# Cross-attention followed by a routed mixture-of-experts feed-forward layer

A Trainium2 kernel in raw Bass, and a series of changes to it. Each change is traced through the code, then its result is given.

The kernel handles the batches in chunks of two and, for each chunk, runs one slot per expert, the shared expert included, so NX slots per chunk and NX * C in all. In slot n the scalar engine applies `expert_silu`, the vector engine forms `act[:, n % 4, :]`, and the tensor engine's `down` for an expert, placed two or three slots later by `downs_in`, adds its product into `OUT_B`. For the experts in `DIVIDED`, the scalar engine copies `act` into `act_head`, the vector engine stores the difference in `act_rest`, both with three buffers, and `down` multiplies the parts separately. Attention, layer norms and routing of other chunks are placed into the slots by per-engine tables. Engines are ordered only by counting semaphores such as `act_sb`, `act_head_sb`, `act_rest_sb` and `y_ps`.

## The inputs

The reference program's inputs, by name, type and shape:

~~~text
x: float32 [8, 256, 128]
ctx_768: float32 [8, 256, 96]
L0_xattn_Wq: float32 [128, 128]
L0_xattn_Wk: float32 [128, 96]
L0_xattn_Wv: float32 [128, 96]
L0_xattn_Wo: float32 [128, 128]
L0_ffn_gate_w: float32 [128, 8]
L0_ffn_gate_b: float32 [8]
L0_ffn_sw1: float32 [1, 128, 256]
L0_ffn_sb1: float32 [1, 256]
L0_ffn_sw2: float32 [1, 128, 128]
L0_ffn_sb2: float32 [1, 128]
L0_ffn_rw1: float32 [8, 128, 256]
L0_ffn_rb1: float32 [8, 256]
L0_ffn_rw2: float32 [8, 128, 128]
L0_ffn_rb2: float32 [8, 128]
~~~

## The kernel

This version passes the check below. Parts that the changes do not touch are left out, as marked.

~~~python
from contextlib import ExitStack
import concourse.bass as bass
from concourse import mybir
F32 = mybir.dt.float32
F32R = mybir.dt.float32r
ALU = mybir.AluOpType
ACT = mybir.ActivationFunctionType
X = mybir.AxisListType.X
P = 128
EPS = 1e-5
TINY = 2.0 ** -125
def xattn_moe_kernel(nc, x, ctx, wq, wk, wv, wo, gate_w, gate_b, sw1, sb1, sw2, sb2, rw1, rb1, rw2, rb2, out):
    B, S, D = x.shape
    DC = ctx.shape[2]
    E = rw1.shape[0]
    NX = E + 1
    FF = rw2.shape[1]
    IB = S // P
    CB = 2
    TC = CB * IB
    N = TC * P
    C = B // CB
    HEAD_ROWS, REST_ROWS, ROWS_END = 64, 96, 112
    BY_PRODUCT = 2
    assert D == P and FF == P and N == 512 and NX % 3 == 0
    with ExitStack() as stack:
        def sb(name, shape, dt=F32):
            return stack.enter_context(nc.sbuf_tensor(name, shape, dt))
        def sem(name):
            return stack.enter_context(nc.semaphore(name))
        bank = [stack.enter_context(nc.psum_tensor(f"bank{i}", [P, 512], F32)) for i in range(8)]
# ... lines 32 to 95 left out
        cw_dram = nc.dram_tensor("cw_dram", [C, E, N], F32).ap()
# ... lines 97 to 132 left out
        def tiles(c):
            return slice(TC * c, TC * (c + 1))
        def per_token(v, shape):
            return v.unsqueeze(2).broadcast_to(shape)
        CW_B, OUT_B, PROB, LATE = bank[3], bank[4], bank[5:7], bank[7]
        TOKENS = LATE
        TILE_BANKS = [LATE, *PROB, OUT_B]
        FOUR_BANKS_FROM, TOKENS_AT = 4, 7
        def hid(n, half):
            if n < FOUR_BANKS_FROM:
                return bank[(2 * n + half) % 3]
            return bank[((3, 0), (2, 1))[half][(n - FOUR_BANKS_FROM) % 2]]
        def early(c):
            return bank[3:5] if c == 1 else PROB
        def values(c):
            return bank[2 - c] if c <= 1 else PROB[0]
        def groups(c):
            return [[0], [1]] if c == 0 else [[0, 1]]
        def upto(c, g):
            return g + 1 if c == 0 else c + CB
        def upto_batch(c, j):
            return j + 1 if c == 0 else c + CB
        def done(c):
            return c + CB
        def batch_tiles(js):
            return range(IB * js[0], IB * (js[-1] + 1))
        def batch_cols(js):
            return slice(S * js[0], S * (js[-1] + 1))
        def u_groups(c):
            return [[0], [1]] if c <= 1 else [[0, 1]]
        def u_count(c, j):
            return CB * c + j + 1 if c <= 1 else c + CB + 1
        def u_bank(c, g):
            return bank[2] if c <= 1 and g == 1 else early(c)[1]
        def late(c, g):
            return bank[2] if c == 0 and g == 1 else LATE
        def average(c):
            return bank[0] if c == 1 else LATE
        GROUPS = [(0, 1), (1, 3), (3, 6), (6, NX)]
        CW_GROUPS = [(0, 1), (1, 2), (2, 4), (4, E)]
        def by_product(c, e):
            return c == 0 and 1 <= e <= BY_PRODUCT
        def arrivals(c, g):
            return c + 1 if CW_GROUPS[g][0] >= BY_PRODUCT else c
        def cw_group(e):
            return next(g for g, (lo, hi) in enumerate(CW_GROUPS) if lo <= e - 1 < hi)
        def group_of(e):
            return next(g for g, (lo, hi) in enumerate(GROUPS) if lo <= e < hi)
        def w1_parts(g):
            lo, hi = GROUPS[g]
            return w1_head[:, lo:hi, :], w1_rest[:, lo:hi, :], w1_sb[:, lo:hi, :]
        PE_AT = {'transpose_inputs': [-4, 1], 'project_u': [-4, 2], 'project_v': [-4, 2], 'scores': [-3, 1], 'scores_average': [-1, 4], 'attend': [3, 4], 'transpose_x2': [6, 4], 'router': [7, 4], 'transpose_cw': [10, 4], 'transpose_prob': [1, 4]}
        ACT_AT = {'input_copies': [-4, 1], 'u_copies': [-4, 1], 'v_copies': [-4, 1], 'exponentials': [0, 2], 'normalise': [5, 1], 'prob_copies': [2, 2], 'x2_heads': [7, 0], 'router_exp': [9, 1], 'cw_copy': [10, 1]}
        DVE_AT = {'first_statistics': [-8, 0], 'statistics_0': [-4, 2], 'x2_rests': [7, 0], 'statistics_1': [-2, 0], 'variance': [-1, 1], 'scale': [-1, 2], 'residual': [3, 2], 'second_shift': [4, 2], 'router_logits': [8, 0], 'router_select': [8, 2], 'router_weights': [9, 0]}
        POOL_AT = {'first_rstd': [-9, 1], 'scores_rstd': [-2, 0], 'second_rstd': [4, 0]}
        OPENING = {("exponentials", 1), ("transpose_prob", 1), ("prob_copies", 1), ("router_exp", 0),
                   ("transpose_inputs", 2), ("input_copies", 2), ("project_u", 2), ("u_copies", 2),
                   ("router_weights", 0), ("first_statistics", 2), ("project_v", 2), ("v_copies", 2),
                   ("transpose_cw", 0), ("cw_copy", 0), ("attend", 1)}
        EARLIER = 2
        def slot_of(c, slot):
            if c == 0:
                return slot - NX
            n = (c - 1) * NX + slot - EARLIER
            return max(n, 0) if c >= 2 else n
        def due(table, n, place):
            return [(piece, c) for piece, (slot, where) in table.items() for c in range(C)
                    if where == place and slot_of(c, slot) == n and (piece, c) not in OPENING]
        def parts(n):
            return [(0, slice(0, N))] if n < NX * C - 1 else [(h, slice(h * N // 2, (h + 1) * N // 2)) for h in range(2)]
        def out_parts(c):
            return parts(NX * (c + 1) - 1)
        LAST = NX * C - 1
        STRAIGHT = 2
        UNREAD = 6
        DOWN_BEHIND, CLOSE_FROM = 3, NX * (C - 1) + 1
        DIVIDED = [n for n in range(NX - 1, LAST - STRAIGHT)
                   if n >= NX * (C - 1) or n % NX in ((0, 1, 2, 7, 8) if n < NX * 2 else (0, 7, 8))]
        def parts_slot(m):
            return m + 1 if m >= CLOSE_FROM or m % NX in (0, 2) else m + 2
        def parts_place(m):
            if m >= CLOSE_FROM:
                return "between"
            return {7: "first", 2: "last"}.get(m % NX, "between")
        def divided_in(n, places):
            return [m for m in range(n - 2, n) if m in DIVIDED and parts_slot(m) == n and parts_place(m) in places]
        def downs_in(n):
            return [m for m in range(n - DOWN_BEHIND, n - 1) if m >= 0 and m == n - (2 if m >= CLOSE_FROM else DOWN_BEHIND)]
        W2_GROUPS = [(0, 5), (5, NX)]
        def divided(n):
            return DIVIDED.index(n) + 1
        block = stack.enter_context(nc.Block())
        @block.sync
        def _(sp):
            def load_x(c):
                sp.dma_start(x_sb[:, tiles(c), :].rearrange("p (b i) d -> p b i d", i=IB),
                             x_dram[:, CB * c:CB * (c + 1)]).then_inc(x_in[c], 16)
            def load_ctx(c):
                sp.dma_start(ctx_sb[:, tiles(c), :].rearrange("p (b i) d -> p b i d", i=IB),
                             ctx_dram[:, CB * c:CB * (c + 1)]).then_inc(ctx_in[c], 16)
            load_ctx(0)
            load_x(0)
            load_x(1)
            load_ctx(1)
            sp.dma_start(gate_w_sb[:, :], gate_w).then_inc(gate_in, 16)
            sp.dma_start(w1_sb[:, 0, :], sw1[0]).then_inc(sw1_in, 16)
            sp.dma_start(b1_rows[0:1, :], sb1).then_inc(small_in, 16)
            sp.dma_start(b1_rows[1:NX, :], rb1).then_inc(small_in, 16)
            sp.dma_start(w1_sb[:, 1:NX, :], rw1.rearrange("e d f -> d e f")).then_inc(rw1_in, 16)
            load_ctx(2)
            load_x(2)
            sp.dma_start(gate_b_sb[:, :], gate_b.partition_broadcast(P)).then_inc(small_in, 16)
            sp.dma_start(w2_sb[:, 0, :], sw2[0]).then_inc(w2_in, 16)
            sp.dma_start(w2_sb[:, 1:NX, :], rw2.rearrange("e f d -> f e d")).then_inc(w2_in, 16)
            sp.wait_ge(consts_ready, 1)
            for at in (HEAD_ROWS, HEAD_ROWS + E, REST_ROWS, REST_ROWS + E):
                sp.dma_start(b2_rows[at:at + E, :], rb2).then_inc(b2_in, 16)
            sp.dma_start(sb2_col[:, :], sb2.rearrange("a d -> d a")).then_inc(b2_in, 16)
            load_x(3)
            load_ctx(3)
            def spread_weights(c):
                sp.wait_ge(cwrow_sb, c + 1)
                sp.dma_start(cw_dram[c], cw_rows[:, c % 2, :]).then_inc(cw_out, 16)
                sp.wait_ge(cw_out, 16 * (c + 1))
                for g, (lo, hi) in enumerate(CW_GROUPS):
                    if arrivals(c, g) == 0:
                        continue
                    if arrivals(c, g) >= 2:
                        if hi == 1:
                            sp.wait_ge(act_sb, NX * (c - 1) + 2)
                        else:
                            sp.wait_ge(scaled_sb, E * (c - 1) + hi - (c - 1))
                    sp.dma_start(cw_all[:, lo:hi, :], cw_dram[c, lo:hi].partition_broadcast(P)).then_inc(cw_in[g], 16)
            spread_weights(0)
            for c in range(C):
                if c + 1 < C:
                    spread_weights(c + 1)
                if len(out_parts(c)) == 1:
                    sp.wait_ge(final_sb, c + 1)
# ... lines 272 to 279 left out
        def _(pool):
            order = [0]
            def wait_own(ins):
                order[0] += 1
                ins.then_inc(pool_order, 1)
                pool.wait_ge(pool_order, order[0])
            def first_rstd(c):
                pool.wait_ge(ln_var[0], c + 1)
                if c >= 2:
                    pool.wait_ge(negmax_sb, c - 1)
                pool.tensor_tensor(row_powers[:, c % 2], ln_veps[:, 2 * (c % 2), :].unsqueeze(1).broadcast_to([P, 2, TC]),
                                   powers[:, :, :], ALU.pow).then_inc(ln_r[0], 1)
            def second_rstd(c, g):
                js = groups(c)[g]
                pool.wait_ge(ln_var[1], upto(c, g))
                if c >= 1:
                    pool.wait_ge(xn_ready, done(c - 1))
                t = slice(IB * js[0], IB * (js[-1] + 1))
                pool.tensor_tensor(ln_rstd[:, t], ln_veps[:, 1, t], minus_half[:, t], ALU.pow).then_inc(ln_r[1], 1)
            def scores_rstd(c):
                pool.wait_ge(simvar_sb, c + 1)
                if c >= 1:
                    pool.wait_ge(prob_sb, CB * c)
                pool.tensor_tensor(sim_r[:, :], sim_veps[:, :], minus_half[:, 0:CB], ALU.pow).then_inc(simr_sb, 1)
            def gate_rests():
                pool.wait_ge(gate_head_sb, 1)
                pool.tensor_tensor(gate_parts[:, 1, :], gate_w_sb[:, :], gate_parts[:, 0, :].bitcast(F32), ALU.subtract).then_inc(gate_rest_sb, 1)
            def w1_rests(g):
                head, rest, whole = w1_parts(g)
                pool.wait_ge(w1_head_sb[g], 1)
                pool.tensor_tensor(rest, whole, head.bitcast(F32), ALU.subtract).then_inc(w1_rest_sb[g], 1)
            def b2_rests():
                low = slice(REST_ROWS, REST_ROWS + 2 * E)
                pool.wait_ge(b2_head_sb, 1)
                pool.wait_ge(w1_rest_sb[2], 1)
                pool.tensor_tensor(b2_parts[low, :], b2_rows[low, :], b2_parts[low, :].bitcast(F32), ALU.subtract).then_inc(b2_ready, 1)
                pool.wait_ge(b2_ready, 1)
            wait_own(pool.memset(minus_half[:, :], -0.5))
            wait_own(pool.memset(ident[:, :], 0.0))
            pool.affine_select(out=ident[:, :], in_=ident[:, :], compare_op=ALU.not_equal, fill=1.0, base=0,
                               pattern=[[-1, P]], channel_multiplier=1).then_inc(ident_ready, 1)
            pool.memset(pick[:, :, :].bitcast(F32), 0.0).then_inc(pick_clear, 1)
            pool.memset(b2_rows[:, :], 0.0).then_inc(consts_ready, 1)
            pool.memset(mean_of_partitions[:, :], 1.0 / (2 * IB * P)).then_inc(consts_ready, 1)
            pool.memset(powers[:, 0, :], -0.5)
            wait_own(pool.memset(powers[:, 1, :], -1.0))
            wait_own(pool.memset(tie[:, :, :], 0.0))
            for e in range(1, E):
                pool.memset(tie[:, e, 0:e], -TINY).then_inc(consts_ready, 1)
            pool.memset(cw_t[:, :].bitcast(F32), 0.0).then_inc(consts_ready, 1)
            pool.memset(cw_cols[:, :, :], 0.0).then_inc(consts_ready, 1)
            first_rstd(0)
            first_rstd(1)
            scores_rstd(0)
            pool.wait_ge(negmax_sb, 1)
            gate_rests()
            w1_rests(0)
            w1_rests(1)
            second_rstd(0, 0)
            second_rstd(0, 1)
            scores_rstd(1)
            pool.wait_ge(cw_sb, 1)
            w1_rests(2)
            b2_rests()
            pieces = {"first_rstd": first_rstd, "second_rstd": lambda c: second_rstd(c, 0), "scores_rstd": scores_rstd}
            for n in range(NX * C):
                if n == 2:
                    w1_rests(3)
                for piece, c in due(POOL_AT, n, 0):
                    pieces[piece](c)
                for piece, c in due(POOL_AT, n, 1):
                    pieces[piece](c)
        @block.scalar
        def _(scalar):
            copy = scalar.copy
            def x_copy(c):
                scalar.wait_ge(xt_ps, c + 1)
                if c >= 2:
                    scalar.wait_ge(sim_ps, CB * (c - 1))
                copy(x_t[:, c % 2, :], early(c)[0][:, :]).then_inc(xt_sb, 1)
            def ctx_copy(c):
                scalar.wait_ge(ctxt_ps, c + 1)
                if c >= 2:
                    scalar.wait_ge(v_ps, c - 1)
                copy(ctx_t[:, c % 2, :], early(c)[1][0:DC, :]).then_inc(ctxt_sb, 1)
            def u_copy(c):
                for g, js in enumerate(u_groups(c)):
                    scalar.wait_ge(u_ps, u_count(c, js[-1]))
                    if c >= 2:
                        scalar.wait_ge(sim_ps, CB * (c - 1))
                    scalar.mul(u_sb[:, c % 2, batch_cols(js)], u_bank(c, g)[:, batch_cols(js)], 1.0 / D).then_inc(u_ready, 1)
            def v_copy(c):
                scalar.wait_ge(v_ps, c + 1)
                copy(v_sb[:, c].rearrange("p t d -> p (t d)"), values(c)[:, :]).then_inc(v_ready, 1)
            def exponential(c, j, i):
                return scalar.activation(prob[:, j, i, :], early(c)[j][:, i * S:(i + 1) * S], ACT.Exp,
                                         bias=neg_max[:, IB * j + i:IB * j + i + 1],
                                         scale=row_scale[:, IB * j + i:IB * j + i + 1],
                                         accum_out=row_sum[:, j, i:i + 1])
            def exponentials(c):
                scalar.wait_ge(negmax_sb, c + 1)
                if c >= 1:
                    scalar.wait_ge(probt_ps, CB * c)
                    scalar.wait_ge(x1_ready, done(c - 1))
                for j in range(CB):
                    for i in range(IB):
                        last = exponential(c, j, i)
                    last.then_inc(prob_sb, 1)
            def prob_copy(m):
                j = m % CB
                scalar.wait_ge(probt_ps, m + 1)
                if m >= CB:
                    scalar.wait_ge(attn_ps, done(m // CB - 1))
                copy(prob_t[:, j].rearrange("p k q -> p (k q)"), PROB[j][:, :]).then_inc(probt_sb, 1)
            def first_chunk_normalise(tiles_here):
                for i in tiles_here:
                    scalar.wait_ge(shift_sb, i // IB + 1)
                    last = scalar.activation(xn[:, i, :], x1[:, i, :], ACT.Identity, bias=ln_shift[:, i:i + 1], scale=ln_rstd[:, i:i + 1])
                last.then_inc(xn_ready, 1)
            def normalise(c, g):
                scalar.wait_ge(shift_sb, c + 1)
                scalar.wait_ge(x2t_ps, done(c - 1))
                for i in batch_tiles(groups(c)[g]):
                    last = scalar.activation(xn[:, i, :], x1[:, TC * c + i, :], ACT.Identity, bias=ln_shift[:, i:i + 1], scale=ln_rstd[:, i:i + 1])
                last.then_inc(xn_ready, 1)
            def x2_heads(c, g):
                cols = batch_cols(groups(c)[g])
                scalar.wait_ge(x2t_ps, upto(c, g))
                copy(x2_head[:, c, cols], late(c, g)[:, cols]).then_inc(x2_head_sb, 1)
            def router_exp(c):
                scalar.wait_ge(gz_sb, c + 1)
                if c >= 1:
                    scalar.wait_ge(cw_sb, c)
                scalar.activation(g_exp[:, :, :], g_z[:, :, :], ACT.Exp).then_inc(gexp_sb, 1)
# ... lines 414 to 425 left out
            def w1_heads(g):
                head, _, whole = w1_parts(g)
                copy(head, whole).then_inc(w1_head_sb[g], 1)
            def w2_heads(g):
                lo, hi = W2_GROUPS[g]
                scalar.wait_ge(w2_in, 32)
                copy(w2_head[:, lo:hi, :], w2_sb[:, lo:hi, :]).then_inc(w2_head_sb, 1)
            def act_heads(n):
                scalar.wait_ge(act_sb, n + 1)
                scalar.wait_ge(y_ps, n - 2)
                copy(act_head[:, n % 3, :], act[:, n % 4, :]).then_inc(act_head_sb, 1)
            def expert_silu(c, e):
                n, k = NX * c + e, e % 3
                scalar.wait_ge(a_ps, n + 1)
                if n >= 3:
                    scalar.wait_ge(act_sb, n - 2)
                for _, cols in parts(n):
                    scalar.activation(silu[:, k, cols], hid(n, 0)[:, cols], ACT.Silu, bias=b1_cols[:, 0, e:e + 1]).then_inc(silu_sb, 1)
            def out_bias(c):
                scalar.wait_ge(y_ps, NX * (c + 1) - (STRAIGHT if c == C - 1 else 0))
                if c >= 1:
                    scalar.wait_ge(tok_ps, c)
                for _, cols in out_parts(c):
                    scalar.activation(out_t[:, cols], OUT_B[:, cols], ACT.Identity, bias=sb2_col[:, :]).then_inc(outt_sb, 1)
# ... lines 450 to 459 left out
            copy(gate_parts[:, 0, :], gate_w_sb[:, :]).then_inc(gate_head_sb, 1)
            scalar.wait_ge(sw1_in, 16)
            w1_heads(0)
            scalar.wait_ge(setup_ps, 2)
            copy(vo_w[:, :], bank[0][0:DC, D:2 * D]).then_inc(setup_sb, 1)
            ctx_copy(1)
            v_copy(0)
            x_copy(1)
            u_copy(1)
            exponentials(0)
            prob_copy(0)
            prob_copy(1)
            scalar.wait_ge(rw1_in, 16)
            w1_heads(1)
            w1_heads(2)
            x_copy(2)
            scalar.wait_ge(small_in, 16 * 3)
            scalar.wait_ge(setup_ps, 3)
            scalar.wait_ge(simavg_ps, 2)
            copy(b1_cols[:, :, :].rearrange("p h e -> p (h e)"), bank[0][:, N - 2 * NX:N]).then_inc(setup_sb, 1)
            ctx_copy(2)
            first_chunk_normalise(range(0, IB))
            v_copy(1)
            x2_heads(0, 0)
            v_copy(2)
            x2_heads(0, 1)
            u_copy(2)
            exponentials(1)
            router_exp(0)
            expert_silu(0, 0)
            expert_silu(0, 1)
            cw_copy(0)
            prob_copy(2)
            prob_copy(3)
            scalar.wait_ge(b2_in, 16 * 5)
            copy(b2_parts[:, :], b2_rows[:, :]).then_inc(b2_head_sb, 1)
            def input_copies(c):
                ctx_copy(c)
                x_copy(c)
            def prob_copies(c):
                for j in range(CB):
                    prob_copy(CB * c + j)
            pieces = {"input_copies": input_copies, "u_copies": u_copy, "v_copies": v_copy, "exponentials": exponentials,
                      "prob_copies": prob_copies, "x2_heads": lambda c: x2_heads(c, 0),
                      "normalise": lambda c: normalise(c, 0), "router_exp": router_exp, "cw_copy": cw_copy}
            for n in range(NX * C):
                c, e = n // NX, n % NX
                if e == DOWN_BEHIND and c >= 1:
                    out_bias(c - 1)
                for piece, k in due(ACT_AT, n, 0):
                    pieces[piece](k)
                for m in divided_in(n, ("first",)):
                    act_heads(m)
                if n >= 2:
                    expert_silu(c, e)
                for m in divided_in(n, ("between",)):
                    act_heads(m)
                if n == 2:
                    w1_heads(3)
                for piece, k in due(ACT_AT, n, 1):
                    pieces[piece](k)
                for piece, k in due(ACT_AT, n, 2):
                    pieces[piece](k)
                for m in divided_in(n, ("last",)):
                    act_heads(m)
                if n in (5, 6):
                    w2_heads(n - 5)
            out_bias(C - 1)
        @block.vector
        def _(dve):
            order = [0]
            def own(ins):
                order[0] += 1
                return ins.then_inc(dve_order, 1)
            def wait_own():
                dve.wait_ge(dve_order, order[0])
            def center_qk():
                dve.wait_ge(qk_ps, 1)
                own(dve.tensor_reduce(qk_sum[:, :], bank[1][0:DC, 0:D], X, ALU.add))
                wait_own()
                dve.tensor_scalar(qk_t[:, :], bank[1][0:DC, 0:D], float(D), qk_sum[:, :], ALU.mult, ALU.subtract).then_inc(qk_ready, 1)
            def ln_moments(which, c, src, ts):
                for i in ts:
                    own(dve.bn_stats(ln_stats[:, which, i, :], src[:, TC * c + i, :]))
            def ln_variance(which, c, ts):
                wait_own()
                for i in ts:
                    own(dve.bn_aggr(ln_mv[:, which, i, :], ln_stats[:, which, i, :]))
                wait_own()
                if which == 0 and c >= 2:
                    dve.wait_ge(ln_r[0], c - 1)
                elif which == 1 and c >= 1:
                    dve.wait_ge(ln_r[1], done(c - 1))
                t = slice(ts[0], ts[-1] + 1)
                dve.tensor_scalar(ln_veps[:, which if which == 1 else 2 * (c % 2), t], ln_mv[:, which, t, 1], EPS, None, ALU.add).then_inc(ln_var[which], 1)
            def second_shift(c, g):
                ts = batch_tiles(groups(c)[g])
                t = slice(ts[0], ts[-1] + 1)
                dve.wait_ge(ln_r[1], upto(c, g))
                if c >= 1:
                    dve.wait_ge(xn_ready, done(c - 1))
                dve.scalar_tensor_tensor(ln_shift[:, t], ln_mv[:, 1, t, 0], -1.0, ln_rstd[:, t], ALU.mult, ALU.mult).then_inc(shift_sb, 1)
            def scores_statistics(m):
                j = m % CB
                scores = early(m // CB)[j]
                dve.wait_ge(sim_ps, m + 1)
                if m >= CB:
                    dve.wait_ge(negmax_sb, m // CB)
                for i in range(IB):
                    own(dve.bn_stats(sim_stats[:, IB * j + i].rearrange("p h k -> p (h k)"), scores[:, i * S:(i + 1) * S]))
            def scores_maxima(m):
                j = m % CB
                own(dve.tensor_reduce(row_max[:, IB * j:IB * (j + 1)],
                                      early(m // CB)[j][:, :].rearrange("p (i k) -> p i k", i=IB), X, ALU.max))
            def scores_moments(c):
                wait_own()
                own(dve.tensor_tensor(sim_sq[:, :, :], sim_stats[:, :, :, 1], sim_stats[:, :, :, 1], ALU.mult))
                wait_own()
                own(dve.scalar_tensor_tensor(sim_ex2[:, :, :], sim_stats[:, :, :, 2], 2.0 / S, sim_sq[:, :, :], ALU.mult, ALU.add))
                dve.wait_ge(ln_r[0], c + 1)
# ... lines 580 to 595 left out
            def scores_scale(c):
                dve.wait_ge(simr_sb, c + 1)
                if c >= 1:
                    dve.wait_ge(prob_sb, CB * c)
                own(dve.tensor_tensor(row_scale[:, :].rearrange("p (j i) -> p j i", i=IB),
                                      row_powers[:, c % 2, 0, :].rearrange("p (j i) -> p j i", i=IB),
                                      sim_r[:, :].unsqueeze(2).broadcast_to([P, CB, IB]), ALU.mult))
                wait_own()
                dve.scalar_tensor_tensor(neg_max[:, :], row_max[:, :], -1.0, row_scale[:, :], ALU.mult, ALU.mult).then_inc(negmax_sb, 1)
# ... lines 605 to 615 left out
            def second_statistics(c, g):
                dve.wait_ge(x1_ready, upto(c, g))
                ts = batch_tiles(groups(c)[g])
                ln_moments(1, c, x1, ts)
                ln_variance(1, c, ts)
            def x2_rests(c, g):
                cols = batch_cols(groups(c)[g])
                dve.wait_ge(x2_head_sb, upto(c, g))
                dve.tensor_tensor(x2_rest[:, c, cols], late(c, g)[:, cols], x2_head[:, c, cols].bitcast(F32), ALU.subtract).then_inc(x2_rest_sb, 1)
# ... lines 625 to 648 left out
            def router_weights(c):
# ... lines 650 to 668 left out
                dve.tensor_tensor(rests, whole.unsqueeze(2).broadcast_to(twice), heads, ALU.subtract).then_inc(cw_sb, 1)
            def first_expert_gate(c, between):
                n = NX * c + 1
                k = n % 3
                dve.wait_ge(silu_sb, n + 1)
                dve.wait_ge(b_ps, n + 1)
                dve.wait_ge(y_ps, n - 3)
                dve.scalar_tensor_tensor(act[:, n % 4, :], hid(n, 1)[:, :], b1_cols[:, 1, 1:2], silu[:, k, :], ALU.add, ALU.mult).then_inc(raw_act_sb, 1)
                between()
                dve.wait_ge(cw_in[cw_group(1)], 16 * arrivals(c, cw_group(1)))
                dve.wait_ge(raw_act_sb, c)
                dve.tensor_tensor(act[:, n % 4, :], act[:, n % 4, :], cw_all[:, 0, :], ALU.mult).then_inc(act_sb, 1)
            def expert_gate(c, e, between):
                n, k = NX * c + e, e % 3
                for h, cols in parts(n):
                    dve.wait_ge(silu_sb, n + 1 + h)
                    if by_product(c, e):
                        dve.wait_ge(cw_ps, e)
                        dve.tensor_tensor(silu[:, k, cols], silu[:, k, cols], CW_B[:, cols], ALU.mult).then_inc(scaled_sb, 1)
                    elif e >= 1:
                        dve.wait_ge(cw_in[cw_group(e)], 16 * arrivals(c, cw_group(e)))
                        dve.tensor_tensor(silu[:, k, cols], silu[:, k, cols], cw_all[:, e - 1, cols], ALU.mult).then_inc(scaled_sb, 1)
                between()
                for h, cols in parts(n):
                    if e >= 1:
                        dve.wait_ge(scaled_sb, E * c + e + h - c)
                    dve.wait_ge(b_ps, n + 1)
                    if n >= 4:
                        dve.wait_ge(y_ps, n - 3)
                    dve.scalar_tensor_tensor(act[:, n % 4, cols], hid(n, 1)[:, cols], b1_cols[:, 1, e:e + 1], silu[:, k, cols],
                                             ALU.add, ALU.mult).then_inc(act_sb, 1)
            def w2_rests():
                dve.wait_ge(w2_head_sb, len(W2_GROUPS))
                dve.tensor_tensor(w2_rest[:, :, :], w2_sb[:, :, :], w2_head[:, :, :].bitcast(F32), ALU.subtract).then_inc(w2_rest_sb, 1)
            def act_rests(n):
                dve.wait_ge(act_head_sb, divided(n))
                dve.tensor_tensor(act_rest[:, n % 3, :], act[:, n % 4, :], act_head[:, n % 3, :].bitcast(F32), ALU.subtract).then_inc(act_rest_sb, 1)
            def final(c):
                rows = x1[:, tiles(c), :].rearrange("p t d -> p (t d)")
                if c < C - 1:
                    dve.wait_ge(tok_ps, c + 1)
                    dve.tensor_tensor(rows[:, :], TOKENS[:, :], rows[:, :], ALU.add).then_inc(final_sb, 1)
                else:
                    for i in range(TC):
                        dve.wait_ge(tok_ps, c + 1 + i)
                        t = TC * c + i
                        dve.tensor_tensor(x1[:, t, :], TILE_BANKS[i][:, 0:D], x1[:, t, :], ALU.add).then_inc(final_sb, 1)
            def first_statistics(c):
                dve.wait_ge(x_in[c], 16)
                ln_moments(0, c, x_sb, range(TC))
                ln_variance(0, c, range(TC))
# ... lines 720 to 725 left out
            first_statistics(0)
            first_statistics(1)
            scores_statistics(0)
            scores_statistics(1)
            scores_moments(0)
            scores_maxima(0)
            scores_variance(0)
            scores_maxima(1)
            scores_scale(0)
            scores_statistics(2)
            scores_statistics(3)
            scores_moments(1)
            scores_maxima(2)
            residual(0, 0)
            second_statistics(0, 0)
            residual(0, 1)
            second_shift(0, 0)
            second_statistics(0, 1)
            scores_variance(1)
            dve.wait_ge(ln_r[1], 2)
            dve.wait_ge(xn_ready, 1)
            for i in range(IB, TC):
                last = dve.tensor_scalar(xn[:, i, :], x1[:, i, :], ln_mv[:, 1, i, 0:1], ln_rstd[:, i:i + 1], ALU.subtract, ALU.mult)
            last.then_inc(xn_ready, 1)
            x2_rests(0, 0)
            scores_maxima(3)
            scores_scale(1)
            x2_rests(0, 1)
            dve.wait_ge(consts_ready, 1 + E)
            router_logits(0)
            router_select(0)
            router_weights(0)
            dve.wait_ge(setup_sb, 3)
            def attention_output(c):
                residual(c, 0)
                second_statistics(c, 0)
            def statistics_0(c):
                scores_statistics(CB * c)
                scores_maxima(CB * c)
            def statistics_1(c):
                scores_statistics(CB * c + 1)
                scores_moments(c)
                scores_maxima(CB * c + 1)
            pieces = {"first_statistics": first_statistics, "statistics_0": statistics_0, "statistics_1": statistics_1,
                      "variance": scores_variance, "scale": scores_scale, "residual": attention_output,
                      "second_shift": lambda c: second_shift(c, 0), "x2_rests": lambda c: x2_rests(c, 0),
                      "router_logits": router_logits, "router_select": router_select, "router_weights": router_weights}
            def run(n, place):
                for piece, c in due(DVE_AT, n, place):
                    pieces[piece](c)
            for n in range(NX * C):
                c, e = n // NX, n % NX
                if e == TOKENS_AT and c >= 1:
                    final(c - 1)
                run(n, 0)
                def between():
                    for m in divided_in(n, ("first", "between")):
                        act_rests(m)
                    run(n, 1)
                if e == 1 and c >= 1:
                    first_expert_gate(c, between)
                else:
                    expert_gate(c, e, between)
                for m in divided_in(n, ("last",)):
                    act_rests(m)
                if n == 0:
                    first_statistics(2)
                if n == NX:
                    w2_rests()
                run(n, 2)
            final(C - 1)
        @block.tensor
        def _(pe):
            def mm(dst, lhs, rhs, start=True, stop=True):
                return pe.matmul(dst, lhs, rhs, start=start, stop=stop, skip_group_check=True)
            def transpose_x(c):
                pe.wait_ge(x_in[c], 16)
                if c >= 2:
                    pe.wait_ge(probt_sb, 1 if c == 2 else CB * c - 1)
                for i in range(TC):
                    last = pe.transpose(early(c)[0][:, i * P:(i + 1) * P], x_sb[:, TC * c + i, :], ident[:, :])
                last.then_inc(xt_ps, 1)
            def transpose_ctx(c):
                pe.wait_ge(ctx_in[c], 16)
                if c >= 2:
                    pe.wait_ge(probt_sb, CB if c == 2 else CB * c)
                for i in range(TC):
                    last = pe.transpose(early(c)[1][0:DC, i * P:(i + 1) * P], ctx_sb[:, TC * c + i, :], ident[:, :])
                last.then_inc(ctxt_ps, 1)
            def project_u(c):
                pe.wait_ge(ctxt_sb, c + 1)
                if c == 1:
                    pe.wait_ge(v_ready, 1)
                for g, js in enumerate(u_groups(c)):
                    mm(u_bank(c, g)[:, batch_cols(js)], qk_t[:, :], ctx_t[:, c % 2, batch_cols(js)]).then_inc(u_ps, 1)
            def project_v(c):
                pe.wait_ge(ctxt_sb, c + 1)
                if c >= 2:
                    pe.wait_ge(xt_sb, c + 1)
                    pe.wait_ge(probt_sb, 1 if c == 2 else CB * c - 1)
                for i in range(TC):
                    last = mm(values(c)[:, i * D:(i + 1) * D], ctx_t[:, c % 2, i * P:(i + 1) * P], vo_w[:, :])
                last.then_inc(v_ps, 1)
            def batch_scores(c, j):
                pe.wait_ge(u_ready, u_count(c, j))
                for i in range(IB):
                    q = (IB * j + i) * P
                    last = mm(early(c)[j][:, i * S:(i + 1) * S], x_t[:, c % 2, q:q + P], u_sb[:, c % 2, j * S:(j + 1) * S])
                last.then_inc(sim_ps, 1)
            def scores(c):
                pe.wait_ge(xt_sb, c + 1)
                if c >= 2:
                    pe.wait_ge(v_ready, c + 1)
                    pe.wait_ge(probt_sb, CB * c)
                for j in range(CB):
                    batch_scores(c, j)
            def scores_average(c):
                pe.wait_ge(simstat_sb, c + 1)
                if c == 0:
                    pe.wait_ge(consts_ready, 2)
                elif c == 1:
                    pe.wait_ge(setup_sb, 2)
                else:
                    pe.wait_ge(lg_sb, c)
                mm(average(c)[:, 0:4 * TC], mean_of_partitions[:, :], sim_mom[:, :, :, :].rearrange("p k t h -> p (k t h)")).then_inc(simavg_ps, 1)
            def transpose_batch_prob(c, j):
                pe.wait_ge(prob_sb, CB * c + j + 1)
                for k in range(IB):
                    for i in range(IB):
                        last = pe.transpose(PROB[j][:, k * S + i * P:k * S + (i + 1) * P],
                                            prob[:, j, i, k * P:(k + 1) * P], ident[:, :])
                last.then_inc(probt_ps, 1)
            def transpose_prob(c):
                for j in range(CB):
                    transpose_batch_prob(c, j)
            def attend_group(c, g):
                for j in groups(c)[g]:
                    pe.wait_ge(probt_sb, CB * c + j + 1)
                    for i in range(IB):
                        for k in range(IB):
                            last = mm(late(c, g)[:, (IB * j + i) * D:(IB * j + i + 1) * D], prob_t[:, j, k, i * P:(i + 1) * P],
                                      v_sb[:, c, IB * j + k, :], start=k == 0, stop=k == IB - 1)
                last.then_inc(attn_ps, 1)
            def attend(c):
                pe.wait_ge(v_ready, c + 1)
                pe.wait_ge(cwt_sb, c)
                pe.wait_ge(cwrow_sb, c)
                attend_group(c, 0)
            def transpose_x2(c, g):
                pe.wait_ge(xn_ready, upto(c, g))
                pe.wait_ge(x1_ready, upto(c, g))
                for i in batch_tiles(groups(c)[g]):
                    last = pe.transpose(late(c, g)[:, i * P:(i + 1) * P], xn[:, i, :], ident[:, :])
                last.then_inc(x2t_ps, 1)
# ... lines 880 to 918 left out
            def spread_cw(e):
                if e == 1:
                    pe.wait_ge(cwt_sb, 1)
                    pe.wait_ge(pick_ready, 1)
                    pe.wait_ge(prob_sb, 2 * CB)
                else:
                    pe.wait_ge(scaled_sb, e - 1)
                mm(CW_B[:, :], pick[:, e - 1, :], cw_t[:, :]).then_inc(cw_ps, 1)
            def down(n):
# ... lines 928 to 935 left out
                if n == 0:
                    pe.wait_ge(w2_in, 32)
                first, final = e == 0, n in (NX * (c + 1) - 1, LAST - STRAIGHT)
                if n in DIVIDED:
                    pe.wait_ge(w2_rest_sb, 1)
                    pe.wait_ge(act_rest_sb, divided(n))
                    mm(OUT_B[:, :], w2_head[:, e, :], act_head[:, k, :], first, False)
                    mm(OUT_B[:, :], w2_rest[:, e, :], act_head[:, k, :], False, False)
                    mm(OUT_B[:, :], w2_head[:, e, :], act_rest[:, k, :], False, final).then_inc(y_ps, 1)
                else:
                    pe.wait_ge(act_sb, n + 1)
                    mm(OUT_B[:, :], w2_sb[:, e, :], act[:, n % 4, :], first, final).then_inc(y_ps, 1)
            def to_tokens(c):
                pe.wait_ge(lg_sb, min(c + 3, C))
# ... lines 950 to 1021 left out
            def transpose_inputs(c):
                transpose_ctx(c)
                transpose_x(c)
# ... lines 1025 to 1027 left out
            def run(n, place):
                for piece, c in due(PE_AT, n, place):
                    pieces[piece](c)
# ... lines 1031 to 1063 left out
_INS = ['x', 'ctx_768', 'L0_xattn_Wq', 'L0_xattn_Wk', 'L0_xattn_Wv', 'L0_xattn_Wo', 'L0_ffn_gate_w', 'L0_ffn_gate_b',
        'L0_ffn_sw1', 'L0_ffn_sb1', 'L0_ffn_sw2', 'L0_ffn_sb2', 'L0_ffn_rw1', 'L0_ffn_rb1', 'L0_ffn_rw2', 'L0_ffn_rb2']
_OUTS = [((8, 256, 128), 'float32')]
def kernel(**inputs):
# ... lines 1068 to 1073 left out
    for name in _INS:
        a = _np.ascontiguousarray(inputs[name])
        arrays[f"in_{name}_dram"] = a
        args.append(nc.dram_tensor(f"in_{name}_dram", a.shape, _mybir.dt.from_np(a.dtype), kind="ExternalInput").ap())
    for i, (shape, dtype) in enumerate(_OUTS):
        dt = _mybir.dt.from_np(_np.dtype(dtype))
        args.append(nc.dram_tensor(f"out_{i}_dram", shape, dt, kind="ExternalOutput").ap())
# ... lines 1081 to 1085 left out
~~~

## The check

Each version is built for the chip and then run in the instruction-level simulator with its race detector on. The run must end, and the outputs must be finite and agree with the reference within bounds. A version can fail by a data race (a PSUM bank conflict among them), a semaphore race, a deadlock, NaN or inf, wrong values, a read of memory that it has not written, or a refusal by the build. The simulator fills memory that was never written with NaN and refuses most reads of bytes that still belong to an earlier tile.

## Change 1, to the kernel above

~~~diff
--- before.py
+++ after.py
@@ -209,11 +209,11 @@
         DIVIDED = [n for n in range(NX - 1, LAST - STRAIGHT)
                    if n >= NX * (C - 1) or n % NX in ((0, 1, 2, 7, 8) if n < NX * 2 else (0, 7, 8))]
         def parts_slot(m):
-            return m + 1 if m >= CLOSE_FROM or m % NX in (0, 2) else m + 2
+            return m + 1 if m >= CLOSE_FROM or m % NX in (0, 2, 7, 8) else m + 2
         def parts_place(m):
             if m >= CLOSE_FROM:
                 return "between"
-            return {7: "first", 2: "last"}.get(m % NX, "between")
+            return {7: "first", 8: "behind", 2: "last"}.get(m % NX, "between")
         def divided_in(n, places):
             return [m for m in range(n - 2, n) if m in DIVIDED and parts_slot(m) == n and parts_place(m) in places]
         def downs_in(n):
@@ -343,7 +343,7 @@
             b2_rests()
             pieces = {"first_rstd": first_rstd, "second_rstd": lambda c: second_rstd(c, 0), "scores_rstd": scores_rstd}
             for n in range(NX * C):
-                if n == 2:
+                if n == 3:
                     w1_rests(3)
                 for piece, c in due(POOL_AT, n, 0):
                     pieces[piece](c)
@@ -512,7 +512,7 @@
                     act_heads(m)
                 if n >= 2:
                     expert_silu(c, e)
-                for m in divided_in(n, ("between",)):
+                for m in divided_in(n, ("between", "behind", "last")):
                     act_heads(m)
                 if n == 2:
                     w1_heads(3)
@@ -520,8 +520,6 @@
                     pieces[piece](k)
                 for piece, k in due(ACT_AT, n, 2):
                     pieces[piece](k)
-                for m in divided_in(n, ("last",)):
-                    act_heads(m)
                 if n in (5, 6):
                     w2_heads(n - 5)
             out_bias(C - 1)
@@ -778,15 +776,17 @@
                 if e == TOKENS_AT and c >= 1:
                     final(c - 1)
                 run(n, 0)
+                for m in divided_in(n, ("first",)):
+                    act_rests(m)
                 def between():
-                    for m in divided_in(n, ("first", "between")):
+                    for m in divided_in(n, ("between",)):
                         act_rests(m)
                     run(n, 1)
                 if e == 1 and c >= 1:
                     first_expert_gate(c, between)
                 else:
                     expert_gate(c, e, between)
-                for m in divided_in(n, ("last",)):
+                for m in divided_in(n, ("behind", "last")):
                     act_rests(m)
                 if n == 0:
                     first_statistics(2)
~~~

The change moves the splitting of `act` for the last two experts of a chunk one slot earlier, places `act_heads` and `act_rests` anew within slots, and delays `w1_rests(3)` to slot 3. Two things are to be checked: whether `act_heads` and `act_rests` both follow `DIVIDED` order, as `divided(n)` counts, and whether `act_heads` ahead of `expert_silu` closes no cycle of waits through `act_sb` and `y_ps`.

With NX = 9 and C = 4, `DIVIDED` is 8 to 11, 16 to 18 and 25 to 32, fifteen tiles. `parts_slot` gives them slots 9, 10, 12, 12, then 17, 18, 19, then 26 to 33, which never decrease. Only slot 12 holds two tiles: the scalar engine's middle loop takes 10 and then 11, and the vector engine takes 10 inside `between()` and 11 in the closing loop. Each of the four places is named once on each engine, so every tile gets one call on each, in the order that `divided(n)` counts.

The tiles with place "first" are 16 and 25. In slot 17 `act_heads(16)` waits for `act_sb` 17 and `y_ps` 14. The former comes from slot 16's gate, fed by slot 16's `expert_silu`, which is already issued. The latter is `down(13)`, placed in slot 16 and undivided, so it asks for `act_sb` 14. In slot 26, `act_heads(25)` asks for `act_sb` 26 and for `y_ps` 23, which is the undivided `down(22)`. `act_rests(16)` waits for `act_head_sb` 5, issued ahead of slot 17's `expert_silu`. On Pool, `w1_rests(3)` waits for `w1_head_sb[3]` 1, raised in scalar slot 2, and `second_rstd(1)`, now ahead of it, waits for `ln_var[1]` 3 from vector slot 1 and for `xn_ready` 2 from before the loops. No circle closes.

Verdict: it passes the check.

Result: the version passed the check.

## Change 2, on top of change 1

~~~diff
--- before.py
+++ after.py
@@ -343,7 +343,7 @@
             b2_rests()
             pieces = {"first_rstd": first_rstd, "second_rstd": lambda c: second_rstd(c, 0), "scores_rstd": scores_rstd}
             for n in range(NX * C):
-                if n == 3:
+                if n == 2:
                     w1_rests(3)
                 for piece, c in due(POOL_AT, n, 0):
                     pieces[piece](c)
@@ -512,7 +512,7 @@
                     act_heads(m)
                 if n >= 2:
                     expert_silu(c, e)
-                for m in divided_in(n, ("between", "behind", "last")):
+                for m in divided_in(n, ("between",)):
                     act_heads(m)
                 if n == 2:
                     w1_heads(3)
@@ -520,6 +520,8 @@
                     pieces[piece](k)
                 for piece, k in due(ACT_AT, n, 2):
                     pieces[piece](k)
+                for m in divided_in(n, ("last",)):
+                    act_heads(m)
                 if n in (5, 6):
                     w2_heads(n - 5)
             out_bias(C - 1)
~~~

The change returns `w1_rests(3)` to slot 2, and on the scalar engine restricts the middle `act_heads` loop to "between" and runs "last" at the slot's end. Two things are to be checked: whether every tile in `DIVIDED` gets an `act_heads` call that its `act_rests` can wait for through `act_head_sb`, and whether `w1_rests(3)` on Pool waits for a `w1_head_sb[3]` increment that can arrive.

With NX = 9, `parts_place` gives "behind" to tiles 8, 17 and 26. The scalar loops now name "first", "between" and "last"; the vector engine's closing loop still names "behind". In slot 9, behind expert 9's gate, `act_rests(8)` waits for `act_head_sb` 1. The first `act_heads` call is tile 9's, in slot 10: its `act_sb` 10 was raised by that gate, and its `y_ps` 7 is the undivided `down(6)`. It writes `act_head[:, 0, :]` and raises the count to 1.

`act_rests(8)` is released and reads `act_head[:, 2, :]`. The first call that writes index 2 is `act_heads(11)`, which needs `act_sb` 12 from slot 11, behind this read. The memory was never written. The same gap would stall slot 10, where `act_rests(9)` needs a second increment while `act_heads(10)` needs the `act_sb` 11 issued behind it; slot 9 comes first.

`w1_heads(3)` in scalar slot 2 stands behind `expert_silu` alone and raises `w1_head_sb[3]` once. Pool's wait for 1 is met, and `second_rstd(1)` follows it in slot 2.

Verdict: it reads memory that it has not written, or goes out of bounds.

Result: the version read memory that it had not written, or went out of bounds.

~~~text
RuntimeError: Attempt to read data for sbuf tensor act_head (id: 82) accessed memory that's uninitialized
~~~

## Change 3, to the kernel above

~~~diff
--- before.py
+++ after.py
@@ -213,7 +213,7 @@
         def parts_place(m):
             if m >= CLOSE_FROM:
                 return "between"
-            return {7: "first", 2: "last"}.get(m % NX, "between")
+            return {7: "first", 8: "behind", 2: "last"}.get(m % NX, "between")
         def divided_in(n, places):
             return [m for m in range(n - 2, n) if m in DIVIDED and parts_slot(m) == n and parts_place(m) in places]
         def downs_in(n):
@@ -512,7 +512,7 @@
                     act_heads(m)
                 if n >= 2:
                     expert_silu(c, e)
-                for m in divided_in(n, ("between",)):
+                for m in divided_in(n, ("between", "behind", "last")):
                     act_heads(m)
                 if n == 2:
                     w1_heads(3)
~~~

The change gives the last expert of a chunk the place "behind" in `parts_place` and adds "behind" and "last" to the middle `act_heads` loop. Two things are to be checked: whether the loops over `act_heads` issue each tile of `DIVIDED` once, as `act_head_sb` is counted, and whether the vector engine issues `act_rests` for each of those tiles before `down` waits on `act_rest_sb`.

On the scalar engine the middle loop names "between", "behind" and "last", and the loop at the slot's end names "last" again. Tile 8, now "behind", is issued once, in slot 10, followed by tile 9. Tile 11, "last" in slot 12, is issued twice, a surplus `act_head_sb` increment. Each of those calls waits for `y_ps` 9, which is the completion of `down(8)`, so whatever `down(8)` does is met first.

On the vector engine `between()` names "first" and "between", and the closing loop names "last". "behind" is in neither, so `act_rests` is issued for none of tiles 8, 17 and 26. In slot 10 `act_rests(9)` waits for `act_head_sb` 2, which the two scalar calls supply, writes `act_rest[:, 0, :]` and raises `act_rest_sb` to 1.

`down(8)` waits for `divided(8)` = 1 and is released by that increment. Its third product reads tile 8's `act_rest` buffer, index 8 % 3 = 2. The first write there is `act_rests(11)`, behind expert 12's gate, which itself waits for `y_ps` 9. The read meets memory never written.

Verdict: it reads memory that it has not written, or goes out of bounds.

Result: the version read memory that it had not written, or went out of bounds.

~~~text
RuntimeError: Attempt to read data for sbuf tensor act_rest (id: 83) accessed memory that's uninitialized
~~~
